# A change to a kernel

A Trainium2 kernel in raw Bass. Each change is traced through the code before it is run; then its result is given, and at the end why.

## The inputs

The reference program's inputs, by name, type and shape:

~~~text
L0_attn_x: float32 [16, 256, 128]
L0_attn_qkv_w: float32 [128, 384]
L0_attn_qkv_b: float32 [384]
L0_attn_out_w: float32 [128, 128]
L0_attn_out_b: float32 [128]
L0_attn_g_attn: float32 [128]
L0_attn_b_attn: float32 [128]
L0_attn_g1: float32 [128]
L0_attn_b1: float32 [128]
L0_attn_g2: float32 [128]
L0_attn_b2: float32 [128]
L0_attn_w_ctx: float32 [128, 128]
L0_attn_w_x: float32 [128, 128]
L0_attn_b_inl: float32 [128]
L0_attn_ff_w1: float32 [128, 512]
L0_attn_ff_b1: float32 [512]
L0_attn_ff_w2: float32 [512, 128]
L0_attn_ff_b2: float32 [128]
L0_ffn_up: float32 [8, 256, 128]
L0_ffn_gate: float32 [8, 256, 128]
L0_ffn_down: float32 [8, 128, 256]
L0_ffn_router: float32 [8, 128]
L0_ffn_w_up_s: float32 [256, 128]
L0_ffn_w_gate_s: float32 [256, 128]
L0_ffn_w_down_s: float32 [128, 256]
L0_c: float32 [16, 128]
L0_wmod: float32 [128, 768]
L1_attn_Wp: float32 [128, 40]
L1_attn_bp: float32 [40]
L1_attn_Wv: float32 [128, 128]
L1_attn_Wo: float32 [128, 128]
L1_ffn_router_w: float32 [128, 8]
L1_ffn_up_w: float32 [7, 128, 512]
L1_ffn_gate_w: float32 [7, 128, 512]
L1_ffn_down_w: float32 [7, 512, 128]
L1_ffn_shared_up_w: float32 [128, 512]
L1_ffn_shared_gate_w: float32 [128, 512]
L1_ffn_shared_down_w: float32 [512, 128]
L1_c: float32 [16, 128]
L1_wmod: float32 [128, 768]
~~~

## The kernel

This version passes the check below. Parts that the changes do not touch are left out, as marked.

~~~python
import concourse.bass as bass
from concourse import mybir
from contextlib import ExitStack
FP32 = mybir.dt.float32
BF16 = mybir.dt.bfloat16
ALU = mybir.AluOpType
ACT = mybir.ActivationFunctionType
AX_X = mybir.AxisListType.X
P = 128
BATCH, SEQ, D = 16, 256, 128
TOK = BATCH * SEQ
CH = 512
NCH = TOK // CH
BPC = CH // SEQ
HEADS0, HD0 = 16, 8
HEADS1, HD1, DEPTH = 8, 16, 5
LEAVES = 2 ** DEPTH
FF = 512
STEPS, DT = 8, 0.1
EPS = 1e-5
E0, HID0 = 8, 256
E1, HID1, R1 = 7, 512, 8
ALPHA = 2.0
TILES = TOK // P
SLOTS = TILES + 7
ROW = D + 2
RING, OUTS = 12, 8
SQ = P // 32
def adaln_kernel(nc, a):
    ctx = ExitStack()
    with ctx:
        def sb(name, shape, dt=FP32):
            return ctx.enter_context(nc.sbuf_tensor(name, shape, dt))
        def sem(name):
            return ctx.enter_context(nc.semaphore(name))
        X = sb("X", [P, TOK])
        H = sb("H", [P, TILES * ROW])
        N = sb("N", [P, TOK])
        ATT = sb("ATT", [P, TOK])
        XS = sb("XS", [P, TOK])
        V = N
        ident = sb("ident", [P, P])
        identb = sb("identb", [P, P], BF16)
        center = sb("center", [P, P])
        meanm = sb("meanm", [P, P])
        maskqk = sb("maskqk", [P, P], BF16)
        maskkq = sb("maskkq", [P, P], BF16)
        qmask = sb("qmask", [P, 4])
        prefix = sb("prefix", [P, P])
        before = sb("before", [P, P])
        ones = sb("ones", [P, P])
        rank = sb("rank", [P, 8])
        upto = sb("upto", [P, 8, 8])
        tile_starts = sb("tile_starts", [P, 40])
        tile_ids = sb("tile_ids", [P, 40])
        token_ids = sb("token_ids", [P, TILES], mybir.dt.int32)
        wqkv = sb("wqkv", [P, 3 * D])
        wout = sb("wout", [P, D])
        wctx = sb("wctx", [P, D])
        wx = sb("wx", [P, D])
        wxs = sb("wxs", [P, D])
# ... lines 62 to 78 left out
        VAW = 2 * HEADS0 * 32 + 32
# ... lines 80 to 109 left out
        def table(x, n):
            return x[:, n * 256:(n + 1) * 256].rearrange("p (t e) -> p t e", e=8)
        qm_flat = qm[:, :, :, :].rearrange("p a g t -> p (a g t)")
        pr_flat = pr[:, :]
        lgt, less, expl, cand, onehot, cnt_a, cnt_b = [table(qm_flat, n) for n in range(7)]
        steps8 = pr_flat[:, 0:320]
        place = table(pr_flat, 2)
        small = sb("small", [P, 8, 40])
        pos = sb("pos", [P, TILES], mybir.dt.int32)
        eid = sb("eid", [P, 40], mybir.dt.int32)
        slot_in = sb("slot_in", [P, RING, ROW])
        slot_out = xnb[:, 2:4, :].rearrange("p a (b d) -> p (a b) d", d=D)
        rows = [H[:, :].rearrange("p (t c) -> p t c", c=ROW), region[:, 0:TILES * ROW].rearrange("p (t c) -> p t c", c=ROW)]
        sorted_rows = [nc.dram_tensor(f"sorted_rows{l}", (SLOTS * P, ROW), FP32) for l in range(2)]
        token_rows = [nc.dram_tensor(f"token_rows{l}", (TOK + SLOTS * P, D), FP32) for l in range(2)]
        PS = ctx.enter_context(nc.psum_tensor("PS", [P, 8, CH], FP32))
        C_QB, C_KB, C_OUTB, C_GA, C_BA, C_G1, C_B1, C_G2, C_B2, C_INL, C_FB2 = range(11)
        def col(n):
            return cols[:, n:n + 1]
        ld_x, ld_c, ld_a, ld_b, ld_m0, ld_l1, ld_m1 = [sem(f"ld_{n}") for n in ("x", "c", "a", "b", "m0", "l1", "m1")]
        credit = sem("credit")
        mod_silu, mod_ps, mod_step = sem("mod_silu"), sem("mod_ps"), sem("mod_step")
        ln_cen, ln_sq, ln_var, ln_lv, ln_rs, ln_xn, ln_out = [sem("ln_" + n) for n in ("cen", "sq", "var", "lv", "rs", "xn", "out")]
        a_qkps, a_q, a_vps, a_va = [sem("a_" + n) for n in ("qkps", "q", "vps", "va")]
        a_s, a_mx, a_st, a_sp, a_mt, a_m = [sem("a_" + n) for n in ("s", "mx", "st", "sp", "mt", "m")]
        a_t, a_p, a_cut, a_sm, a_av = [sem("a_" + n) for n in ("t", "p", "cut", "sm", "av")]
        a_ln, a_rec, a_on, a_pj, a_att, a_h = [sem("a_" + n) for n in ("ln", "rec", "on", "pj", "att", "h")]
        i_p, i_u, i_d, i_v, i_x, i_h, i_w = [sem("i_" + n) for n in ("p", "u", "d", "v", "x", "h", "w")]
        f_h, f_g, f_y, f_hy, f_x = [sem("f_" + n) for n in ("h", "g", "y", "hy", "x")]
        b_zv, b_z, b_va, b_ez, b_lv, b_lt, b_lf, b_w, b_lw, b_st = [
            sem("b_" + n) for n in ("zv", "z", "va", "ez", "lv", "logits", "lf", "w", "lw", "st")]
        b_s, b_p, b_av, b_ln, b_rec, b_on, b_pj, b_x = [
            sem("b_" + n) for n in ("s", "p", "av", "ln", "rec", "on", "pj", "x")]
        RS = [{n: sem(f"r{l}_{n}") for n in (
            "xt", "xt_sb", "logits", "s_gate", "onehot", "counts", "step", "pos",
            "dispatched", "s_up", "s_silu", "s_hidden", "s_sum", "s_x",
            "xk", "xf", "gate", "up", "silu", "hidden", "ht", "hf", "down", "y", "back", "x")} for l in range(2)]
        r_load, r_sent = [sem(f"r_load{n}") for n in range(RING)], [sem(f"r_sent{n}") for n in range(RING)]
        for l in range(2):
            RS[l]["load"], RS[l]["sent"] = r_load, r_sent
        r_rows = [sem(f"r_rows{n}") for n in range(4)]
        r_fill, r_exp, r_lgt = sem("r_fill"), sem("r_exp"), sem("r_lgt")
        st_out = sem("st_out")
        va_ones = sem("va_ones")
        block = ctx.enter_context(nc.Block())
        LN_PSC, LN_PSV = 0, 4
        A_PST, A_PSO, A_PSM = 4, 6, 7
        A_UNITS = 8 * BATCH
        A_LAG = 11
        A_STEPS = 8 * (BATCH + 2)
        B_PSO = 6
        LN_EXP = "natural_log_exp_and_others"
        LN_MODA0, LN_ATTN, LN_G1, LN_G2, LN_MODB0, LN_MODA1, LN_MODB1 = range(7)
        LNO = 4
        LD_M0 = 11 * 16
        MOE = [dict(l=0, E=E0, NH=HID0 // P, HID=HID0, up=up0, gate=gate0, down=down0, rw=rw0, cap=E0 - 1, ln=LN_MODB0),
               dict(l=1, E=E1, NH=HID1 // P, HID=HID1, up=up1, gate=gate1, down=down1, rw=rw1, cap=E1 - 1, ln=LN_MODB1)]
        LOADS = [(SLOTS - r + RING - 1) // RING for r in range(RING)]
        def of_slot(l, k):
            return 16 * (l * LOADS[k % RING] + k // RING + 1)
        @block.sync
        def _(sp):
            for dst, src in ((cT, a["cT"]), (wmod, a["wmod"]), (cols, a["cols"]), (center, a["center"]),
                             (meanm, a["meanm"])):
                sp.dma_start(dst[...], src).then_inc(ld_c, 16)
            for t in range(4):
                s = slice(t * TOK // 4, (t + 1) * TOK // 4)
                sp.dma_start(X[:, s], a["xT"][:, s]).then_inc(ld_x, 16)
            for dst, src in ((wqkv, a["wqkv"]), (wout, a["wout"]), (vb, a["vb"]), (qmask, a["qmask"]),
                             (ident, a["ident"]), (identb, a["identb"]), (maskqk, a["maskqk"]),
                             (maskkq, a["maskkq"])):
                sp.dma_start(dst[...], src).then_inc(ld_a, 16)
            for dst, src in ((wctx, a["wctx"]), (wx, a["wx"]), (w1, a["w1"]), (w2, a["w2"]), (b1c, a["b1c"])):
                sp.dma_start(dst[...], src).then_inc(ld_b, 16)
            for dst, src in ((down0, a["down0"]), (rw0, a["rw0"]),
                             (rank, a["rank"]), (before, a["before"]), (ones, a["ones"]), (upto, a["upto"]),
                             (tile_starts, a["tile_starts"]), (tile_ids, a["tile_ids"]), (token_ids, a["token_ids"])):
                sp.dma_start(dst[...], src).then_inc(ld_m0, 16)
            for dst, src in ((wp, a["wp"]), (bp, a["bp"]), (wv1, a["wv1"]), (wo1, a["wo1"]), (prefix, a["prefix"])):
                sp.dma_start(dst[...], src).then_inc(ld_l1, 16)
            sp.dma_start(rw1[:, :], a["rw1"]).then_inc(ld_m1, 16)
            for l in range(2):
                sp.dma_start(sorted_rows[l][:, :], a["empty_rows"]).then_inc(r_fill, 16)
            sp.wait_ge(a_av, 4 * BATCH)
            for dst, src in ((up0, a["up0"]), (gate0, a["gate0"])):
                sp.dma_start(dst, src).then_inc(ld_m0, 16)
            sp.wait_ge(i_h, NCH)
            for dst, src in ((gate1, a["gate1"]), (down1, a["down1"])):
                sp.dma_start(dst, src).then_inc(ld_m1, 16)
            def tiles(l):
                q = RS[l]
                sp.wait_ge(q["dispatched"], 16 * TILES)
                for k in range(SLOTS):
                    r = k % RING
                    if k >= RING:
                        sp.wait_ge(q["xk"], k - RING + 1)
                        sp.wait_ge(q["y"], k - RING + 1)
                        sp.wait_ge(q["sent"][r], of_slot(l, k - RING))
                    sp.dma_start(slot_in[:, r, :], sorted_rows[l][k * P:(k + 1) * P, :]).then_inc(q["load"][r], 16)
            def returned(l):
                q = RS[l]
                sp.wait_ge(q["s_x"], NCH)
                for r in range(RING):
                    sp.wait_ge(q["sent"][r], 16 * (l + 1) * LOADS[r])
                for n in range(4):
                    sp.dma_start(N[:, 2 * n * CH:2 * (n + 1) * CH].rearrange("p (n d) -> p n d", d=D),
                                 token_rows[l][2 * n * CH:2 * (n + 1) * CH, :].rearrange("(n p) d -> p n d", p=P)
                                 ).then_inc(r_rows[n], 16)
            tiles(0)
            sp.dma_start(up1, a["up1"]).then_inc(ld_m1, 16)
            returned(0)
            tiles(1)
            returned(1)
            for t in range(NCH):
                sp.wait_ge(RS[1]["x"], t + 1)
                sp.dma_start(a["out"][:, t * CH:(t + 1) * CH], X[:, t * CH:(t + 1) * CH]).then_inc(st_out, 16)
            sp.wait_ge(st_out, 16 * NCH)
        @block.tensor
        def _(pe):
            def ln(call, src, ready=None, between=None):
                def centre(k):
                    if ready:
                        ready(k)
                    pe.wait_ge(ln_xn, 8 * call + k + 1)
                    nc.tensor.matmul(PS[:, LN_PSC + k % 4, :], center[:, :], src[:, k * CH:(k + 1) * CH],
                                     start=True, stop=True).then_inc(ln_cen, 1)
                centre(0)
                centre(1)
                for k in range(NCH):
                    t = 8 * call + k
# ... lines 240 to 264 left out
            def project_qk(b):
                if b == 1:
                    pe.wait_ge(a_q, 1)
                elif b:
                    pe.wait_ge(a_m, b - 1)
                x = N[:, b * SEQ:(b + 1) * SEQ]
                nc.tensor.matmul(PS[:, A_PSM, 0:SEQ], wqkv[:, 0:D], x, start=True, stop=True)
                nc.tensor.matmul(PS[:, A_PSM, SEQ:2 * SEQ], wqkv[:, D:2 * D], x, start=True, stop=True).then_inc(a_qkps, 1)
            def project_v(b):
                if b + 1 < BATCH:
                    pe.wait_ge(a_q, b + 2)
                else:
                    pe.wait_ge(a_m, b)
                for n in range(2):
                    m = nc.tensor.matmul(PS[:, A_PSM, n * D:(n + 1) * D], N[:, b * SEQ + n * P:b * SEQ + (n + 1) * P],
                                         wqkv[:, 2 * D:3 * D], start=True, stop=True)
                m.then_inc(a_vps, 1)
            def transpose_maxima(b):
                pe.wait_ge(a_sp, b + 1)
                pe.wait_ge(a_va, b + 1)
                if b >= 2:
                    pe.wait_ge(a_att, b - 1)
                for n, block in enumerate((0, 1, 1)):
                    m = nc.tensor.matmul(PS[:, A_PSM, n * P:(n + 1) * P], mxs[:, block, :], identb[:, :],
                                         start=True, stop=True)
                m.then_inc(a_mt, 1)
            def out_project(b):
                pe.wait_ge(a_on, b + 1)
                if b + 2 < BATCH:
                    pe.wait_ge(a_va, b + 3)
                elif b == BATCH - 2:
                    pe.wait_ge(a_m, BATCH)
                elif b == BATCH - 1:
                    pe.wait_ge(a_att, b)
                nc.tensor.matmul(PS[:, A_PSM, SEQ:2 * SEQ], wout[:, :], ao[:, :], start=True, stop=True).then_inc(a_pj, 1)
            def row_masks(t):
                if t >= 2:
                    pe.wait_ge(a_mx, t - 1)
                for n in range(2):
                    nc.tensor.matmul(PS[:, 2 * (t % 2) + n, P:3 * P].rearrange("p (o k) -> p o k", o=2), identb[:, :],
                                     mask_qk, start=True, stop=True)
# ... lines 306 to 318 left out
            def minus_maxima(v):
                b, g, pair = v // 8, v % 8 // 2, (2 * (v % 2), 2 * (v % 2) + 1)
                if v % 8 == 0:
                    pe.wait_ge(a_m, b + 1)
                if v:
                    pe.wait_ge(a_p, v)
                for j in pair:
                    r = slice(32 * j, 32 * j + 32)
                    nc.tensor.matmul(PS[:, A_PST + j % 2, 0:3 * P], selb[r, g, :], mrow[r, b % 2, :], start=True, stop=True)
# ... lines 328 to 428 left out
            def moe(c):
                E, NH, HID, l = c["E"], c["NH"], c["HID"], c["l"]
                up, gate, down, q = c["up"], c["gate"], c["down"], RS[c["l"]]
                up_f = up.rearrange("p e h -> p (e h)")
                gate_f = gate.rearrange("p e h -> p (e h)")
                down_f = (down[:, :, :, :] if l == 0 else down).rearrange("p e j d -> p (e j d)")
                def route(k):
                    pe.wait_ge(ln_out, LNO + 8 * c["ln"] + k + 1)
# ... lines 437 to 449 left out
                    route(k)
                def shared_in(j):
                    x = N[:, j // NH * CH:(j // NH + 1) * CH]
                    h = slice(j % NH * P, (j % NH + 1) * P)
                    pe.wait_ge(q["s_silu"], j + 1)
                    nc.tensor.matmul(PS[:, j % 2, :], gate[:, E, h], x, start=True, stop=True).then_inc(q["s_gate"], 1)
                    pe.wait_ge(q["s_hidden"], j + 1)
                    nc.tensor.matmul(PS[:, 2 + j % 2, :], up[:, E, h], x, start=True, stop=True).then_inc(q["s_up"], 1)
                def shared_out(j):
                    t, hb = j // NH, j % NH
                    pe.wait_ge(q["s_hidden"], j + 3)
                    if hb == 0 and t >= 2:
                        pe.wait_ge(q["s_x"], t - 1)
                    m = nc.tensor.matmul(PS[:, 4 + t % 2, :], down[:, E, hb, :], rsb[:, j % 2, :],
                                         start=(hb == 0), stop=(hb == NH - 1))
                    if hb == NH - 1:
                        m.then_inc(q["s_sum"], 1)
                shared_in(0)
                pe.wait_ge(q["xt_sb"], NCH)
                pe.wait_ge(q["onehot"], 1)
                oh = onehot.rearrange("p t e -> p (t e)")
                nc.tensor.matmul(PS[:, 6, 0:256], before[:, :], oh, start=True, stop=True)
                nc.tensor.matmul(PS[:, 7, 0:256], ones[:, :], oh, start=True, stop=True).then_inc(q["counts"], 1)
                for j in range(1, NCH * NH):
                    shared_in(j)
                    shared_out(j - 1)
                shared_out(NCH * NH - 1)
                def first_column(k):
                    return pe.value_load(eid[0:1, k:k + 1], min_val=0, max_val=c["cap"] * HID)
                def turn(k):
                    r = k % RING
                    pe.wait_ge(q["load"][r], of_slot(l, k))
                    if k:
                        pe.wait_ge(q["xf"], k)
                    nc.tensor.transpose(PS[:, 7, 0:P], slot_in[:, r, 0:D], ident[:, :]).then_inc(q["xk"], 1)
                def gate_up(k, e):
                    b = k % 2
                    pe.wait_ge(q["xf"], k + 1)
                    if k >= 2:
                        pe.wait_ge(q["silu"], k - 1)
                    nc.tensor.matmul(PS[:, b, 0:HID], xnb[:, b, 0:P], gate_f[:, bass.ds(e, HID)],
                                     start=True, stop=True).then_inc(q["gate"], 1)
                    if k >= 2:
                        pe.wait_ge(q["hidden"], k - 1)
                    nc.tensor.matmul(PS[:, 2 + b, 0:HID], xnb[:, b, 0:P], up_f[:, bass.ds(e, HID)],
                                     start=True, stop=True).then_inc(q["up"], 1)
                def turn_hidden(k):
                    b = k % 2
                    pe.wait_ge(q["hidden"], k + 1)
                    if k >= 2:
                        pe.wait_ge(q["hf"], k - 1)
                    for n in range(NH):
                        m = nc.tensor.transpose(PS[:, 4 + b, n * P:(n + 1) * P], rsb[:, b, n * P:(n + 1) * P], ident[:, :])
                    m.then_inc(q["ht"], 1)
                def sum_down(k, e):
                    b = k % 2
                    pe.wait_ge(q["hf"], k + 1)
                    if k:
                        pe.wait_ge(q["y"], k)
                    for n in range(NH):
                        m = nc.tensor.matmul(PS[:, 6, 0:D], rsb[:, 2 + b, n * P:(n + 1) * P],
                                             down_f[:, bass.ds(e + n * D, D)], start=(n == 0), stop=(n == NH - 1))
                    m.then_inc(q["down"], 1)
                pe.wait_ge(q["pos"], 1)
                pe.wait_ge(q["s_x"], NCH)
                columns = {0: first_column(0)}
                turn(0)
                turn(1)
                for k in range(SLOTS + 2):
                    if k < SLOTS:
                        gate_up(k, columns[k])
                    if k + 1 < SLOTS:
                        columns[k + 1] = first_column(k + 1)
                    if k + 2 < SLOTS:
                        turn(k + 2)
                    if 1 <= k <= SLOTS:
                        turn_hidden(k - 1)
                    if k >= 2:
                        sum_down(k - 2, columns[k - 2])
            def turn_back(l, k):
                q = RS[l]
                pe.wait_ge(r_rows[k // 2], 16 * l + 16)
                if k >= 2:
                    pe.wait_ge(q["x"], k - 1)
                for n in range(4):
                    m = nc.tensor.transpose(PS[:, 6 + k % 2, n * P:(n + 1) * P], N[:, k * CH + n * P:k * CH + (n + 1) * P],
                                            ident[:, :])
                m.then_inc(q["back"], 1)
            pe.wait_ge(ld_m0, LD_M0)
            pe.wait_ge(f_x, NCH)
            moe(dict(MOE[0], ready_pe=None))
            def residual_ready(k):
                pe.wait_ge(RS[0]["x"], k + 1)
                if k + 2 < NCH:
                    turn_back(0, k + 2)
# ... lines 545 to 549 left out
            def project_zv(b):
                if b:
                    pe.wait_ge(b_va, b)
                for n in range(2):
                    x = N[:, b * SEQ + n * P:b * SEQ + (n + 1) * P]
                    nc.tensor.matmul(PS[:, 4, n * 40:(n + 1) * 40], x, wp[:, :], start=True, stop=True)
                    last = nc.tensor.matmul(PS[:, 4, (1 + n) * D:(2 + n) * D], x, wv1[:, :], start=True, stop=True)
                last.then_inc(b_zv, 1)
# ... lines 558 to 567 left out
            def prefix_sums(b):
                pe.wait_ge(b_lf, b + 1)
                nc.tensor.matmul(PS[:, 5, :], prefix[:, :], lf[:, b % 2, :, :].rearrange("p g t -> p (g t)"),
                                 start=True, stop=True).then_inc(b_w, 1)
# ... lines 572 to 609 left out
            def out_project1(b):
                pe.wait_ge(b_on, b + 1)
                nc.tensor.matmul(PS[:, B_PSO + b % 2, 0:SEQ], wo1[:, :], ao[:, :], start=True, stop=True).then_inc(b_pj, 1)
# ... lines 613 to 637 left out
        def _(act):
# ... lines 639 to 641 left out
            for l in range(2):
                nc.scalar.sem_inc(RS[l]["s_silu"], 2)
            act.wait_ge(ld_c, 80)
            nc.scalar.activation(sc[:, :, :], cT[:, :, :], ACT.Silu).then_inc(mod_silu, 1)
            def ln(call, between=None):
                def square(k):
                    act.wait_ge(ln_cen, 8 * call + k + 1)
                    nc.scalar.activation(sqb[:, k % 4, :], PS[:, LN_PSC + k % 4, :], ACT.Square).then_inc(ln_sq, 1)
# ... lines 650 to 665 left out
            def queries(b):
                act.wait_ge(a_qkps, b + 1)
                if b >= 3:
                    act.wait_ge(a_t, 8 * (b - 2))
            def query(b, g):
                m = nc.scalar.activation(qm[:, b % 3, g, :], PS[:, A_PSM, 0:SEQ], ACT.Identity, bias=qbm[:, g:g + 1],
                                         scale=qmask[:, g:g + 1])
                if g == 3:
                    m.then_inc(a_q, 1)
            def keys(b):
                nc.scalar.activation(kf[:, b % 3, :], PS[:, A_PSM, SEQ:2 * SEQ], ACT.Identity, bias=col(C_KB))
            def copy_maxima(b):
                act.wait_ge(a_mt, b + 1)
                if b >= 2:
                    act.wait_ge(a_t, 8 * (b - 1))
                nc.scalar.activation(mrow[:, b % 2, :], PS[:, A_PSM, 0:3 * P], ACT.Copy).then_inc(a_m, 1)
            def exps(v):
                w, j = v // 2, 2 * (v % 2)
                act.wait_ge(a_t, v + 1)
                if w >= 2:
                    act.wait_ge(a_av, w - 1)
                nc.scalar.activation(pw[:, w % 2, j:j + 2, :], PS[:, A_PST:A_PST + 2, 0:3 * P], ACT.Exp).then_inc(a_p, 1)
            def invert_sums(b):
                act.wait_ge(a_sm, 4 * b + 4)
                if b:
                    act.wait_ge(a_on, b)
                nc.scalar.activation(rec[:, :], PS[:, A_PSO, SEQ:2 * SEQ], ACT.Ln).then_inc(a_ln, 1)
                act.wait_ge(a_ln, b + 1)
                nc.scalar.activation(rec[:, :], rec[:, :], ACT.Exp, scale=-1.0).then_inc(a_rec, 1)
            def add_bias(b):
                act.wait_ge(a_pj, b + 1)
                nc.scalar.activation(ATT[:, b * SEQ:(b + 1) * SEQ], PS[:, A_PSM, SEQ:2 * SEQ], ACT.Identity,
                                     bias=col(C_OUTB)).then_inc(a_att, 1)
# ... lines 699 to 721 left out
            ln(LN_G1)
            for q in range(STEPS * NCH):
                act.wait_ge(i_p, q + 1)
                if q >= 4:
                    act.wait_ge(i_v, q - 3)
                nc.scalar.activation(PS[:, 4 + q % 4, :], PS[:, q % 4, :], ACT.Tanh, bias=col(C_INL)).then_inc(i_u, 1)
            nc.scalar.preload_act_table_set(LN_EXP)
            ln(LN_G2)
            with act.Fori(0, NCH // 2) as i:
                for k in range(2):
                    t = i * 2 + k
                    for j in range(FF // P):
                        act.wait_ge(f_h, t * 4 + j + 1)
                        if j == 0:
                            act.wait_ge(f_y, t + 1)
                        nc.scalar.activation(sqb[:, j, :], PS[:, j, :], ACT.Gelu, bias=b1c[:, j:j + 1]).then_inc(f_g, 1)
            def moe(c):
                NH, HID, l, q = c["NH"], c["HID"], c["l"], RS[c["l"]]
                def keep_rows(k):
                    act.wait_ge(q["xt"], k + 1)
                    nc.scalar.activation(rows[l][:, 4 * k:4 * k + 4, 0:D], PS[:, 7, :].rearrange("p (n d) -> p n d", d=D),
                                         ACT.Copy).then_inc(q["xt_sb"], 1)
                ln(c["ln"], lambda k: keep_rows(k - 4) if k >= 4 and k % 2 else None)
                keep_rows(NCH - 3)
                keep_rows(NCH - 1)
                if l:
                    act.wait_ge(q["step"], 2)
                    nc.scalar.activation(expl, less, ACT.Exp).then_inc(r_exp, 1)
                for j in range(NCH * NH):
                    act.wait_ge(q["s_gate"], j + 1)
                    act.wait_ge(q["s_hidden"], j + 1)
                    nc.scalar.activation(sqb[:, j % 2, :], PS[:, j % 2, :], ACT.Silu).then_inc(q["s_silu"], 1)
                def copy_x(k):
                    act.wait_ge(q["xk"], k + 1)
                    nc.scalar.activation(xnb[:, k % 2, 0:P], PS[:, 7, 0:P], ACT.Copy).then_inc(q["xf"], 1)
                def silu(k):
                    b = k % 2
                    act.wait_ge(q["gate"], k + 1)
                    if k >= 2:
                        act.wait_ge(q["hidden"], k - 1)
                    nc.scalar.activation(sqb[:, b, 0:HID], PS[:, b, 0:HID], ACT.Silu).then_inc(q["silu"], 1)
                def weight(k):
                    r = k % RING
                    act.wait_ge(q["down"], k + 1)
                    if k >= OUTS:
                        act.wait_ge(q["sent"][(k - OUTS) % RING], of_slot(l, k - OUTS))
                    nc.scalar.activation(slot_out[:, k % OUTS, :], PS[:, 6, 0:D], ACT.Copy,
                                         scale=slot_in[:, r, D + 1:D + 2]).then_inc(q["y"], 1)
                copy_x(0)
                copy_x(1)
                for k in range(SLOTS + 2):
                    if k < SLOTS:
                        silu(k)
                    if k + 2 < SLOTS:
                        copy_x(k + 2)
                    if k >= 2:
                        weight(k - 2)
            nc.scalar.preload_act_table_set(LN_EXP)
            moe(MOE[0])
            nc.scalar.preload_act_table_set(LN_EXP)
            ln(LN_MODA1)
            def exp_z(b):
                act.wait_ge(b_z, b + 1)
                nc.scalar.activation(ez[:, :], zb[:, :], ACT.Exp, scale=-1.0).then_inc(b_ez, 1)
            def copy_sums(b):
                act.wait_ge(b_w, b + 1)
                nc.scalar.activation(lw[:, b % 2, :, :].rearrange("p g t -> p (g t)"), PS[:, 5, :], ACT.Copy).then_inc(b_lw, 1)
            def exps_wave(w):
                for i in range(2):
                    act.wait_ge(b_s, 2 * w + i + 1)
                    nc.scalar.activation(pw[:, w % 2, 2 * i:2 * i + 2, :], PS[:, 2 * i:2 * i + 2, 0:3 * P], ACT.Exp,
                                         scale=1.0 / DEPTH).then_inc(b_p, 1)
            def invert_sums1(b):
                act.wait_ge(b_av, 2 * b + 2)
                for j in range(4):
                    half, c = 64 * (j % 2), SEQ * (j // 2)
                    last = nc.scalar.activation(rec[32 * j:32 * j + 32, :], PS[half + 32:half + 64, B_PSO + b % 2, c:c + SEQ], ACT.Ln)
                last.then_inc(b_ln, 1)
                act.wait_ge(b_ln, b + 1)
                nc.scalar.activation(rec[:, :], rec[:, :], ACT.Exp, scale=-1.0).then_inc(b_rec, 1)
# ... lines 802 to 816 left out
        def _(dve):
# ... lines 818 to 821 left out
            for l in range(2):
                nc.vector.sem_inc(RS[l]["s_hidden"], 2)
            nc.vector.sem_inc(credit, 1)
            dve.wait_ge(mod_ps, 1)
# ... lines 826 to 872 left out
            def maxima(t):
                g, j, s = t % 8 // 2, 2 * (t % 2), 2 * (t % 2)
                dve.wait_ge(a_s, t + 1)
                nc.vector.reduce_max(mx[:, 1, j:j + 2, g], PS[:, s:s + 2, 0:SEQ], AX_X, negate=True)
                nc.vector.reduce_max(mx[:, 0, j:j + 2, g], PS[:, s:s + 2, SEQ:SEQ + P], AX_X, negate=True).then_inc(a_mx, 1)
# ... lines 878 to 890 left out
            def values(b):
                o = b % 2 * VAW
                dve.wait_ge(a_vps, b + 1)
                if b >= 2:
                    dve.wait_ge(a_av, 4 * (b - 1))
                nc.vector.tensor_tensor(region[:, o:o + 2 * HEADS0 * 32].rearrange("p (k c) -> p k c", c=32)[:, :, 24:32],
                                        PS[:, A_PSM, 0:2 * D].rearrange("p (k d) -> p k d", d=HD0),
                                        vb[:, :, :].rearrange("p n (h d) -> p (n h) d", d=HD0), ALU.add).then_inc(a_va, 1)
            def normalise(b):
                dve.wait_ge(a_rec, b + 1)
                dve.wait_ge(a_av, 4 * b + 4)
                if b:
                    dve.wait_ge(a_pj, b)
                nc.vector.tensor_tensor(ao[:, :], PS[:, A_PSO, 0:SEQ], rec[:, :], ALU.mult).then_inc(a_on, 1)
# ... lines 905 to 920 left out
            def step_of(q):
                return q // (4 * STEPS), q // 4 % STEPS, q % 4
# ... lines 923 to 931 left out
            def velocity(q):
                half, n, k = step_of(q)
                s = slice((4 * half + k) * CH, (4 * half + k + 1) * CH)
                if n:
                    dve.wait_ge(i_d, half * 4 * (STEPS - 1) + 4 * (n - 1) + k + 1)
                    nc.vector.scalar_tensor_tensor(out=V[:, s], in0=V[:, s], scalar=1.0 - DT, in1=PS[:, 4 + k, :],
                                                   op0=ALU.mult, op1=ALU.add).then_inc(i_v, 1)
            def settle(c):
                s = slice(c * CH, (c + 1) * CH)
                dve.wait_ge(i_x, c // 4 * 4 * STEPS + 4 * (STEPS - 1) + c % 4 + 1)
                nc.vector.scalar_tensor_tensor(out=H[:, s], in0=XS[:, s], scalar=DT * DT, in1=H[:, s],
                                               op0=ALU.mult, op1=ALU.add).then_inc(i_h, 1)
# ... lines 944 to 969 left out
            def gated(l, n, ps):
                return nc.vector.scalar_tensor_tensor(out=X[:, n * SEQ:(n + 1) * SEQ], in0=ps,
                                                      scalar=gab[:, 2 * l + 1, n:n + 1], in1=X[:, n * SEQ:(n + 1) * SEQ],
                                                      op0=ALU.mult, op1=ALU.add)
            def moe(c):
                E, NH, HID, l, q = c["E"], c["NH"], c["HID"], c["l"], RS[c["l"]]
                def keep_rows(k):
                    dve.wait_ge(q["xt"], k + 1)
                    nc.vector.tensor_copy(rows[l][:, 4 * k:4 * k + 4, 0:D],
                                          PS[:, 7, :].rearrange("p (n d) -> p n d", d=D)).then_inc(q["xt_sb"], 1)
                ln(c["ln"], N, mod[:, l, 4, :], mod[:, l, 3, :],
# ... lines 981 to 987 left out
                def shared_next(n):
                    for j in range(todo[0], min(todo[0] + n, NCH * NH)):
                        dve.wait_ge(q["s_silu"], j + 3)
                        dve.wait_ge(q["s_up"], j + 1)
                        nc.vector.tensor_tensor(rsb[:, j % 2, :], sqb[:, j % 2, :], PS[:, 2 + j % 2, :],
                                                ALU.mult).then_inc(q["s_hidden"], 1)
                        if j and j % NH == 0:
                            add_shared(j // NH - 1)
                    todo[0] += n
                def add_shared(t):
                    dve.wait_ge(q["s_sum"], t + 1)
                    for b in range(BPC):
                        m = gated(l, t * BPC + b, PS[:, 4 + t % 2, b * SEQ:(b + 1) * SEQ])
                    m.then_inc(q["s_x"], 1)
                done = [0]
                def link(ins):
                    done[0] += 1
                    ins.then_inc(q["step"], 1)
                    dve.wait_ge(q["step"], done[0])
                def over(x, shape):
                    return x.to_broadcast(shape)
                def last_axis(x):
                    return x.rearrange("p (n o) -> p n o", o=1)
                T8 = [P, TILES, 8]
                top, total, invert, weight, place_f = [small[:, n, 0:TILES] for n in range(5)]
                link(nc.vector.reduce_max(top, lgt, AX_X))
                link(nc.vector.tensor_tensor(less, lgt, over(last_axis(top), T8), ALU.subtract))
# ... lines 1015 to 1019 left out
                if l:
# ... lines 1021 to 1024 left out
                    dve.wait_ge(q["xt_sb"], NCH)
                    link(nc.vector.tensor_tensor(rows[l][:, :, D + 1], weight, invert, ALU.mult))
                else:
                    dve.wait_ge(q["xt_sb"], NCH)
                    link(nc.vector.memset(rows[l][:, :, D + 1], 1.0))
                link(nc.vector.tensor_copy(rows[l][:, :, D].bitcast(mybir.dt.int32), token_ids[:, :]))
                if l:
                    shared_next(1)
# ... lines 1033 to 1037 left out
                for n in (1, 2, 4, 8, 16):
                    nc.vector.tensor_copy(dst[:, 0:n, :], src[:, 0:n, :])
                    link(nc.vector.tensor_tensor(dst[:, n:, :], src[:, n:, :], src[:, 0:TILES - n, :], ALU.add))
                    src, dst = dst, src
                    if l and n in (2, 8):
                        shared_next(1)
                per = src[:, TILES - 1, :]
                tiles, ends, base = [small[:, n, 0:8] for n in (5, 6, 7)]
                gt = steps8.rearrange("p (e m) -> p e m", e=8)
                link(nc.vector.tensor_tensor(gt, over(last_axis(per), [P, 8, 40]),
                                             over(tile_starts[:, :].rearrange("p (o m) -> p o m", o=1), [P, 8, 40]), ALU.is_gt))
                link(nc.vector.reduce_sum(tiles, gt, AX_X))
                g8 = steps8[:, 0:64].rearrange("p (e f) -> p e f", e=8)
                link(nc.vector.tensor_tensor(g8, upto[:, :, :], over(tiles.rearrange("p (o f) -> p o f", o=1), [P, 8, 8]), ALU.mult))
                link(nc.vector.reduce_sum(ends, g8, AX_X))
                link(nc.vector.tensor_tensor(base, ends, tiles, ALU.subtract))
                link(nc.vector.tensor_scalar(base, base, float(P), None, ALU.mult))
                if l:
                    shared_next(1)
                link(nc.vector.tensor_tensor(place, src, cum, ALU.add))
                link(nc.vector.tensor_tensor(place, place, cnt, ALU.subtract))
                link(nc.vector.tensor_tensor(place, place, over(base.rearrange("p (o f) -> p o f", o=1), T8), ALU.add))
                link(nc.vector.tensor_tensor(place, place, onehot, ALU.mult))
                link(nc.vector.reduce_sum(place_f, place, AX_X))
                link(nc.vector.tensor_copy(pos[:, :], place_f))
                ge = steps8.rearrange("p (m e) -> p m e", e=8)
                link(nc.vector.tensor_tensor(ge, over(last_axis(tile_ids[:, :]), [P, 40, 8]),
                                             over(ends.rearrange("p (o f) -> p o f", o=1), [P, 40, 8]), ALU.is_ge))
                link(nc.vector.reduce_sum(small[:, 0, :], ge, AX_X))
                nc.vector.tensor_scalar(eid[:, :], small[:, 0, :], float(c["cap"]), float(HID), ALU.min,
                                        ALU.mult).then_inc(q["pos"], 1)
                shared_next(NCH * NH - todo[0])
                add_shared(NCH - 1)
                def gate_hidden(k):
                    b = k % 2
                    dve.wait_ge(q["silu"], k + 1)
                    dve.wait_ge(q["up"], k + 1)
                    if k >= 2:
                        dve.wait_ge(q["ht"], k - 1)
                    nc.vector.tensor_tensor(rsb[:, b, 0:HID], sqb[:, b, 0:HID], PS[:, 2 + b, 0:HID],
                                            ALU.mult).then_inc(q["hidden"], 1)
                def copy_hidden(k):
                    b = k % 2
                    dve.wait_ge(q["ht"], k + 1)
                    if k >= 2:
                        dve.wait_ge(q["down"], k - 1)
                    nc.vector.tensor_copy(rsb[:, 2 + b, 0:HID], PS[:, 4 + b, 0:HID]).then_inc(q["hf"], 1)
                for k in range(SLOTS + 1):
                    if k < SLOTS:
                        gate_hidden(k)
                    if k:
                        copy_hidden(k - 1)
            def add_routed(l, k):
                dve.wait_ge(RS[l]["back"], k + 1)
                for b in range(BPC):
                    m = gated(l, k * BPC + b, PS[:, 6 + k % 2, b * SEQ:(b + 1) * SEQ])
                m.then_inc(RS[l]["x"], 1)
            dve.wait_ge(ld_m0, LD_M0)
            moe(MOE[0])
            add_routed(0, 0)
            add_routed(0, 1)
            ln(LN_MODA1, N, mod[:, 1, 1, :], mod[:, 1, 0, :], ahead=lambda k: add_routed(0, k + 2) if k + 2 < NCH else None)
            dve.wait_ge(ld_l1, 80)
            def values1(b):
                dve.wait_ge(b_zv, b + 1)
                nc.vector.tensor_tensor(zb[:, :], PS[:, 4, 0:80], bp[:, :, :].rearrange("p n z -> p (n z)"), ALU.add).then_inc(b_z, 1)
                for g in range(2):
                    last = nc.vector.tensor_copy(
                        va1[:, b % 4, :, g::2, HD1 * g:HD1 * (g + 1)],
                        PS[:, 4, D:3 * D].rearrange("p (n h d) -> p n h d", n=2, d=HD1)[:, :, g::2, :])
                last.then_inc(b_va, 1)
            def leaves(b):
                dve.wait_ge(b_ez, b + 1)
                L = b * 6
                nc.vector.tensor_scalar(ez[:, :], ez[:, :], 1.0, None, ALU.add).then_inc(b_st, 1)
                dve.wait_ge(b_st, L + 1)
                e = ez[:, :].rearrange("p (h d o) -> p h d o", d=DEPTH, o=1)
                nc.vector.reciprocal(pq[:, :, :, 0:1], e).then_inc(b_st, 1)
                dve.wait_ge(b_st, L + 2)
                nc.vector.tensor_scalar(pq[:, :, :, 1:2], pq[:, :, :, 0:1], -1.0, 1.0, ALU.mult, ALU.add).then_inc(b_st, 1)
                for d in range(2, DEPTH + 1):
                    dve.wait_ge(b_st, L + d + 1)
                    m = 2 ** (d - 1)
                    up = (pq[:, :, 0, :] if d == 2 else levels[d - 1][:, :, :]).rearrange("p h (m o) -> p h m o", o=1)
                    step = pq[:, :, d - 1:d, :]
                    last = nc.vector.tensor_tensor(levels[d][:, :, :].rearrange("p h (m o) -> p h m o", o=2),
                                                   up.to_broadcast([P, 2 * HEADS1, m, 2]),
                                                   step.to_broadcast([P, 2 * HEADS1, m, 2]), ALU.mult)
                    last.then_inc(b_lv if d == DEPTH else b_st, 1)
            def copy_leaves(b):
                dve.wait_ge(b_lt, b + 1)
                nc.vector.tensor_copy(lf[:, b % 2, :, :].rearrange("p g t -> p (g t)"), PS[:, 5, :]).then_inc(b_lf, 1)
            def normalise1(b):
                dve.wait_ge(b_rec, b + 1)
                for j in range(4):
                    half, c = 64 * (j % 2), SEQ * (j // 2)
                    last = nc.vector.tensor_tensor(ao[32 * j:32 * j + 32, :], PS[half:half + 32, B_PSO + b % 2, c:c + SEQ],
                                                   rec[32 * j:32 * j + 32, :], ALU.mult)
                last.then_inc(b_on, 1)
            def residual1(b):
                dve.wait_ge(b_pj, b + 1)
                s = slice(b * SEQ, (b + 1) * SEQ)
                nc.vector.scalar_tensor_tensor(out=X[:, s], in0=PS[:, B_PSO + b % 2, 0:SEQ], scalar=gab[:, 2, b:b + 1],
                                               in1=X[:, s], op0=ALU.mult, op1=ALU.add).then_inc(b_x, 1)
# ... lines 1142 to 1164 left out
        def _(pool):
            def cut(v):
                w, j = v // 2, 2 * (v % 2)
                pool.wait_ge(a_p, v + 1)
                x = pw[:, w % 2, j:j + 2, :]
                for k in range(2):
                    m = nc.gpsimd.affine_select(x[:, :, SEQ * k:SEQ * k + P], x[:, :, SEQ * k:SEQ * k + P], [[0, 2], [1, P]],
                                                ALU.is_ge, 0.0, base=0, channel_multiplier=-1)
                m.then_inc(a_cut, 1)
            def residual(b):
                pool.wait_ge(a_att, b + 1)
                s = slice(b * SEQ, (b + 1) * SEQ)
                nc.gpsimd.tensor_tensor(H[:, s], H[:, s], ATT[:, s], ALU.add).then_inc(a_h, 1)
            def clear_values(x, count, width):
                nc.gpsimd.memset(x, 0.0).then_inc(va_ones, 1)
                for g in range(32 // width):
                    pool.wait_ge(va_ones, count + 1)
                    nc.gpsimd.memset(x[:, :, :, g::32 // width, 32 + width * g:32 + width * (g + 1)], 1.0).then_inc(va_ones, 1)
            nc.gpsimd.memset(region[:, 0:2 * VAW], 0.0).then_inc(va_ones, 1)
            nc.gpsimd.memset(vones[:, :], 0.0).then_inc(va_ones, 1)
            nc.gpsimd.memset(mxs[:, :, :], 0.0).then_inc(va_ones, 1)
            pool.wait_ge(va_ones, 3)
            nc.gpsimd.memset(vones[:, 24:32], 1.0).then_inc(va_ones, 1)
            for v in range(A_UNITS):
                cut(v)
                if v % 8 == 6 and v > 16:
                    residual(v // 8 - 2)
            residual(BATCH - 2)
            residual(BATCH - 1)
            for q in range(STEPS * NCH):
                c = 4 * (q // (4 * STEPS)) + q % 4
                s = slice(c * CH, (c + 1) * CH)
                pool.wait_ge(i_v, q + 1)
                nc.gpsimd.tensor_tensor(XS[:, s], XS[:, s], V[:, s], ALU.add).then_inc(i_x, 1)
            def moe(c):
                l, q = c["l"], RS[c["l"]]
                pool.wait_ge(q["pos"], 1)
                pool.wait_ge(r_fill, 32)
                for n in range(TILES):
                    nc.gpsimd.indirect_dma_start(sorted_rows[l][:, :], bass.IndirectOffsetOnAxis(pos[:, n:n + 1], 0),
                                                 rows[l][:, n, :], None).then_inc(q["dispatched"], 16)
                def send(k):
                    r = k % RING
                    pool.wait_ge(q["y"], k + 1)
                    nc.gpsimd.indirect_dma_start(
                        token_rows[l][:, :], bass.IndirectOffsetOnAxis(slot_in[:, r, D:D + 1].bitcast(mybir.dt.int32), 0),
                        slot_out[:, k % OUTS, :], None).then_inc(q["sent"][r], 16)
                for k in range(SLOTS):
                    send(k)
            moe(MOE[0])
            pool.wait_ge(RS[0]["x"], NCH)
            clear_values(va1, 4, HD1)
            moe(MOE[1])
def kernel(**inputs):
    import numpy as np
    import ml_dtypes
    import concourse.bacc as _bacc
    from concourse.bass_utils import run_bass_kernel_spmd as _run
    g = {k: np.asarray(v) for k, v in inputs.items()}
    f = np.float32
    nc = _bacc.Bacc("TRN2", target_bir_lowering=False, num_devices=1)
    arr = {}
    arr["xT"] = g["L0_attn_x"].reshape(TOK, D).T
    arr["cT"] = np.stack([g["L0_c"].T, g["L1_c"].T], 1)
    arr["wmod"] = np.stack([g["L0_wmod"], g["L1_wmod"]], 1)
    names = ["L0_attn_out_b", "L0_attn_g_attn", "L0_attn_b_attn", "L0_attn_g1", "L0_attn_b1", "L0_attn_g2",
             "L0_attn_b2", "L0_attn_b_inl", "L0_attn_ff_b2"]
    qb = g["L0_attn_qkv_b"].reshape(3, D)
    arr["cols"] = np.stack([qb[0], qb[1]] + [g[n] for n in names] + [np.zeros(D, f)] * 5, 1)
    arr["center"] = (np.eye(D) - 1.0 / D).astype(f)
    arr["meanm"] = np.full((D, D), 1.0 / D, f)
    arr["ident"] = np.eye(P, dtype=f)
    arr["identb"] = np.eye(P).astype(ml_dtypes.bfloat16)
    q, k = np.arange(P)[:, None], np.arange(P)[None, :]
    arr["maskqk"] = np.where(k > q, -1e30, 0.0).astype(ml_dtypes.bfloat16)
    arr["maskkq"] = np.where(k < q, -1e30, 0.0).astype(ml_dtypes.bfloat16)
    arr["qmask"] = np.where((np.arange(P)[:, None] % 32) // HD0 == np.arange(4)[None, :], HD0 ** -0.5, 0.0).astype(f)
# ... lines 1242 to 1248 left out
    arr["b1c"] = g["L0_attn_ff_b1"].reshape(FF // P, P).T
    up = np.concatenate([g["L0_ffn_up"], g["L0_ffn_w_up_s"][None]], 0)
    gate = np.concatenate([g["L0_ffn_gate"], g["L0_ffn_w_gate_s"][None]], 0)
    down = np.concatenate([g["L0_ffn_down"], g["L0_ffn_w_down_s"][None]], 0)
    arr["up0"] = up.transpose(2, 0, 1)
    arr["gate0"] = gate.transpose(2, 0, 1)
    arr["down0"] = down.reshape(E0 + 1, D, HID0 // P, P).transpose(3, 0, 2, 1)
    arr["rw0"] = g["L0_ffn_router"].T
    up = np.concatenate([g["L1_ffn_up_w"], g["L1_ffn_shared_up_w"][None]], 0)
    gate = np.concatenate([g["L1_ffn_gate_w"], g["L1_ffn_shared_gate_w"][None]], 0)
    down = np.concatenate([g["L1_ffn_down_w"], g["L1_ffn_shared_down_w"][None]], 0)
    arr["up1"] = up.transpose(1, 0, 2)
    arr["gate1"] = gate.transpose(1, 0, 2)
    arr["down1"] = down.reshape(E1 + 1, HID1 // P, P, D).transpose(2, 0, 1, 3)
    arr["rw1"] = g["L1_ffn_router_w"]
    arr["wp"] = g["L1_attn_Wp"]
# ... lines 1265 to 1274 left out
    arr["tile_ids"] = np.broadcast_to(np.arange(40), (P, 40)).astype(f)
    arr["token_ids"] = (np.arange(TILES)[None, :] * P + np.arange(P)[:, None]).astype(np.int32)
    empty = np.zeros((SLOTS * P, ROW), f)
    empty.view(np.int32)[:, D] = TOK + np.arange(SLOTS * P)
    arr["empty_rows"] = empty
    arrays, args = {}, {}
    for n, v in arr.items():
        v = np.ascontiguousarray(v)
        arrays[n + "_dram"] = v
        args[n] = nc.dram_tensor(n + "_dram", v.shape, mybir.dt.from_np(v.dtype), kind="ExternalInput").ap()
    args["out"] = nc.dram_tensor("out_dram", (D, TOK), FP32, kind="ExternalOutput").ap()
# ... lines 1286 to 1289 left out
~~~

## The check

Each version is built for the chip and then run in the instruction-level simulator with its race detector on. The run must end, and the outputs must be finite and agree with the reference within bounds. A version can fail by a data race, a semaphore race, a deadlock, NaN or inf, wrong values, a read of memory that it has not written, or a refusal by the build. The simulator fills memory that was never written with NaN and refuses most reads of bytes that still belong to an earlier tile.

## Change 1, to the kernel above

~~~diff
--- before.py
+++ after.py
@@ -25,6 +25,7 @@
 SLOTS = TILES + 7
 ROW = D + 2
 RING, OUTS = 12, 8
+DEEP = 3
 SQ = P // 32
 def adaln_kernel(nc, a):
     ctx = ExitStack()
@@ -1201,6 +1202,8 @@
                 pool.wait_ge(q["pos"], 1)
                 pool.wait_ge(r_fill, 32)
                 for n in range(TILES):
+                    if n >= DEEP:
+                        pool.wait_ge(q["dispatched"], 16 * (n - DEEP + 1))
                     nc.gpsimd.indirect_dma_start(sorted_rows[l][:, :], bass.IndirectOffsetOnAxis(pos[:, n:n + 1], 0),
                                                  rows[l][:, n, :], None).then_inc(q["dispatched"], 16)
                 def send(k):
~~~

### Trace

1. The diff, hunk by hunk.
 - Hunk 1 adds the constant `DEEP = 3`. No buffer or shape depends on it.
 - Hunk 2, in Pool's `moe`, adds `pool.wait_ge(q["dispatched"], 16 * (n - DEEP + 1))` before each scatter with n >= 3. It touches semaphore `r{l}_dispatched`. The scatters, `rows[l]`, `pos` and `sorted_rows[l]` are unchanged.

2. Name check. Is `DEEP` shadowed or unbound? Among the printed names only `DEPTH = 5` resembles it, and `DEEP` sits at module level beside `RING, OUTS`. `q` in `moe` is `RS[c["l"]]`, whose name list contains "dispatched". Both resolve.

3. Counts by hand, with TILES = 4096 // 128 = 32.
 - n = 0, 1, 2: no wait, three scatters issued, at most 48 increments.
 - n = 3: wait for 16.
 - n = 4: wait for 32, with four scatters issued (64).
 - n = 16: wait for 224, with sixteen issued (256).
 - n = 31: wait for 464, with 31 issued (496).
 Every threshold is below what has already been issued.

4. Can the wait hang Pool? The scatters need only `pos` and `r_fill`, both waited for earlier, and no later instruction has to run before scatter n-1 lands. The counter reaches 16n with no further issue. The wait is always satisfiable, so there is no deadlock.

5. Does the slower issue close a cycle elsewhere? SP waits in `tiles(l)` with `sp.wait_ge(q["dispatched"], 16 * TILES)` = 512, the full total. Pool's next work is `send(k)`, waiting for `y` k+1, which follows SP's loads. Those loads follow all 32 scatters, and the added waits come before the last scatter only. The order Pool, SP, PE, ACT, Pool stays open.

6. Are the two layers mixed on one counter? `RS` creates `r0_dispatched` and `r1_dispatched` separately. Layer 1 starts at 0, so the formula without a layer term is right.

7. Which increments can meet the wait at n = 3? Scatters 0, 1 and 2 each carry `.then_inc(q["dispatched"], 16)` with nothing between them. Could the value 16 come from something other than scatter 0's completion? The Trainium skill, on the DMA page, states that a DMA's increment of 16 is up to 16 independent +1 writes, one per engine. It also states that two DMAs in flight sharing one semaphore can pass a wait for the first through the second's early completions. Eight increments of scatter 0 plus eight of scatter 1 give 16 while scatter 0 is half landed.

8. Does the common Pool queue order the three completions? The same page says that two DMAs through the same engine or queue are not ordered by it, and that nothing orders DMAs across the 16 engines. Pool's program order is issue order only. The suspicion stays open here and becomes a fault: 16 of a possible 48 does not name one set of increments.

9. Middle and last trips. At n = 16 the wait is for 224. The preceding wait for 208 established a count, not which scatters gave it, so scatters 13, 14 and 15, and by the same looseness earlier ones, can all contribute. At n = 31 the wait is for 464 out of 496. The ambiguity is present on all 29 waits in each layer.

10. Do other printed DMA waits have this shape? `r_sent` and `r_load` are one semaphore per ring slot, and `of_slot` waits for the previous use before the next is issued. `st_out` is waited for at 16 * NCH, `r_fill` at 32, `ld_l1` at 80, `ld_c` at 80, each its full total. The printed original used `dispatched` only at 512, its total. The added wait is the first printed one on a partial count of a shared counter with several DMAs in flight.

11. Does any data depend on the ambiguous wait? Each scatter reads `rows[l][:, n, :]` and `pos[:, n:n + 1]`, neither rewritten between scatters, and the destination rows differ by `pos`. SP's read of `sorted_rows` waits for 512, which only all 32 completions give. So no data race and no wrong value follows. The defect is in the semaphore protocol itself, which the check examines separately from memory.

12. Operand legality: `wait_ge` on Pool with a plain integer no larger than 464 adds no tensor operand and no space.

13. Weighing. Deadlock, data race and wrong values close through steps 4, 5 and 11. What remains is the wait at n = 3 in layer 0, which increments of scatters 0, 1 and 2 can meet in different mixtures on any schedule that leaves them in flight together. The forecast is a semaphore race reported at the first throttled scatter. The remaining doubt is whether the detector treats one Pool queue's completions as ordered.

Verdict before the run: it fails with a semaphore race (chance of passing: 20 in 100).

### Result

The version failed with a semaphore race.

~~~text
SemaphoreRace: Pool (I-15137) waits for semaphore $177 r0_dispatched >= 16, which can be met by Pool (I-15128) (incremented it to 16) and also by Pool (I-15134) (incremented it to 48): on hardware the wait may pass after either.
~~~

## Trying a fix

Step 7 found it: scatter 3's wait for 16 (I-15137) on $177 `r0_dispatched` can be met after scatter 0 (I-15128) or scatter 2 (I-15134, reaching 48). The wait must count everything issued; draining groups of `DEEP` does so without further semaphores.

~~~diff
--- before.py
+++ after.py
@@ -1203,6 +1203,6 @@
                 pool.wait_ge(r_fill, 32)
                 for n in range(TILES):
-                    if n >= DEEP:
-                        pool.wait_ge(q["dispatched"], 16 * (n - DEEP + 1))
+                    if n and n % DEEP == 0:
+                        pool.wait_ge(q["dispatched"], 16 * n)
                     nc.gpsimd.indirect_dma_start(sorted_rows[l][:, :], bass.IndirectOffsetOnAxis(pos[:, n:n + 1], 0),
                                                  rows[l][:, n, :], None).then_inc(q["dispatched"], 16)
~~~

Before scatters 3, 6, up to 30, Pool waits for 48, 96, up to 480, exactly the total issued. Later increments are ordered after the wait, and at most three scatters stay in flight. SP still waits for 512. No wait needs an unissued scatter, so no deadlock arises. The sliding window becomes groups of three; the remaining doubt is a hidden fault in code left out. Chance of passing: 95 in 100.

The patched version passed the check.

The pass confirms that waits for 48, 96, up to 480 leave no ambiguous count and close no cycle; the patched version was not run on a chip. The patch cures the fault but orders more than needed: scatter 3 now waits for scatters 1 and 2 as well as 0. The sliding window is given up, while the cap of three in flight stays. The sentence before the run that the wait must count everything issued is too strict: an increment that the wait does not count is also safe when it is ordered after the wait or after the increments that the wait counts. By the code, three semaphores used in turn, each waited for before its next scatter is issued, with SP waiting for the full total of all three, would keep the sliding window (not run). No other printed wait needs mending.

## Why change 1 failed

The deciding rule is in the Trainium skill's DMA page: a DMA's 16 is made of separate per-engine increments, the queue does not order completions, and DMAs in flight on one semaphore can fill each other's count. Before the change, SP's wait for 512 was the only printed wait on `dispatched`, and it needs all 32 scatters.

On a chip the wait may pass early, but by the code no data hangs on it: the scatters' sources stay unchanged and SP still waits for 512. Only the throttle loosens (not run).

The trace in hindsight. The forecast was right. Steps 7 and 8 decided it, and both hold. Recounted: 224 with 256 issued at n = 16, 208 at n = 15, 464 with 496 issued at n = 31, and 29 waits per layer all hold. The result settles step 13's doubt about whether the detector takes completions of one Pool queue as ordered, as far as this wait on a shared semaphore goes: here it does not. Step 11's finding that no data depends on the early pass stands by the code and is not run. Step 10 claimed only printed waits. The patched version's pass agrees that the partial counts were the fault.

To carry over. When a throttle is added to a run of DMAs that share one semaphore, check at each wait which increments its value leaves out. Each of them must be ordered after the wait, or after the increments that the wait counts. A wait for the sum of every increment issued so far meets this when the later ones are issued only after the wait. Where a left-out DMA is in flight together with the counted ones, even on one queue, it can help to meet the wait. One semaphore per in-flight position, waited for before its next use is issued, avoids that.
